# A change to a kernel

A Trainium2 kernel in raw Bass. Each change is traced through the code before it is run; then its result is given, and at the end why.

## The inputs

The reference program's inputs, by name, type and shape:

~~~text
L0_attn_hidden_states: float32 [4, 256, 512]
L0_attn_q_a_w: float32 [512, 192]
L0_attn_q_a_norm_w: float32 [192]
L0_attn_q_b_w: float32 [192, 6144]
L0_attn_kv_a_w: float32 [512, 128]
L0_attn_kv_a_norm_w: float32 [64]
L0_attn_kv_b_w: float32 [64, 8192]
L0_attn_o_w: float32 [4096, 512]
L0_attn_idx_wq_w: float32 [512, 2048]
L0_attn_idx_wk_w: float32 [512, 128]
L0_attn_idx_weights_w: float32 [512, 16]
L0_ffn_lora_A: float32 [8, 16, 512]
L0_ffn_lora_B: float32 [8, 512, 16]
L0_ffn_W: float32 [512, 512]
L0_ffn_bias: float32 [512]
L0_ffn_lora_weights: float32 [8]
L1_attn_freqs_cos: float32 [1, 64]
L1_attn_freqs_sin: float32 [1, 64]
L1_attn_wq: float32 [4096, 512]
L1_attn_wk: float32 [1024, 512]
L1_attn_wv: float32 [1024, 512]
L1_attn_wo: float32 [512, 4096]
L1_attn_k_cache: float32 [128, 32, 8, 128]
L1_attn_v_cache: float32 [128, 32, 8, 128]
L1_attn_block_idx: int32 [16]
L1_ffn_w1: float32 [1376, 512]
L1_ffn_w2: float32 [1376, 512]
L1_ffn_w3: float32 [512, 1376]
~~~

## The kernel

This version passes the check below. Parts that the changes do not touch are left out, as marked.

~~~python
from contextlib import ExitStack
import numpy as np
import concourse.bass as bass
from concourse import mybir
F32 = mybir.dt.float32
F32R = mybir.dt.float32r
BF16 = mybir.dt.bfloat16
I32 = mybir.dt.int32
ALU = mybir.AluOpType
ACT = mybir.ActivationFunctionType
AX_X = mybir.AxisListType.X
P = 128
# ... lines 13 to 21 left out
IDX_H, IDX_D, TOPK = 16, 128, 128
SCALE0 = float(NOPE + ROPE) ** -0.5
THETA = 10000.0
PROJ = Q_RANK + KV_RANK + ROPE + IDX_D + IDX_H
G0 = 4
NG0 = H0 // G0
# ... lines 28 to 30 left out
NKV, HD, REP = 8, 128, 4
# ... lines 32 to 44 left out
                0.7229568362236023, 1.0], np.float32)
NF4_BOUNDS = (NF4[:-1] + NF4[1:]) * np.float32(0.5)
# ... lines 47 to 53 stand in the diff
    pass
def passes(pe, out, pairs, start=True, stop=True):
# ... lines 56 to 63 left out
class Norm:
    def __init__(self, c, ctx, name):
        self.c = c
        nc = c.nc
        sem = lambda n: c.sem(f"{name}_{n}")
# ... lines 69 to 72 left out
        sb = lambda n, s, d=F32: ctx.enter_context(nc.sbuf_tensor(f"{name}_{n}", s, d))
# ... lines 74 to 76 left out
    def vector(self, dve, after=lambda t: None):
        c, nc = self.c, self.c.nc
        for t in range(TT):
            nc.vector.bn_stats(self.stats[:, t, :], c.X[:, t, :]).then_inc(self.stats_done, 1)
        for t in range(TT):
            dve.wait_ge(self.stats_done, t + 1)
            nc.vector.bn_aggr(self.mv[:, t, :], self.stats[:, t, :]).then_inc(self.stats_chain, 1)
        dve.wait_ge(self.stats_chain, TT)
        ve, std, r0, a, rstd = (self.tmp[:, i, :] for i in range(5))
        nc.vector.tensor_scalar(ve, self.mv[:, :, 1], EPS, None, ALU.add).then_inc(self.var_ready, 1)
        dve.wait_ge(self.std_ready, 1)
        newton(nc, dve, self.rstd_chain, ve, std, r0, a, rstd)
        for t in range(TT):
            if t >= 2:
                dve.wait_ge(self.z_turned, t - 1)
            nc.vector.tensor_scalar(self.z[:, t % 2, :], c.X[:, t, :], self.mv[:, t, 0:1], rstd[:, t:t + 1],
                                    ALU.subtract, ALU.mult).then_inc(self.z_ready, 1)
            if t:
                self.low(dve, t - 1)
                after(t - 1)
        self.low(dve, TT - 1)
        after(TT - 1)
# ... lines 99 to 131 left out
def setup(c):
    nc = c.nc
    with ExitStack() as ctx:
        sb = lambda n, s, d=F32: ctx.enter_context(nc.sbuf_tensor(n, s, d))
        w_raw, la, lb, lw = sb("w_raw", [P, KT, D]), sb("lora_a", [P, D]), sb("lora_b", [P, D]), sb("lora_w", [P, 1])
        loaded, ident_made, scaled, merged = c.sem("su_loaded"), c.sem("su_ident"), c.sem("su_scaled"), c.sem("su_mm")
        summed, kept = c.sem("su_summed"), c.sem("su_kept")
        x_loaded = c.sem("su_x")
        with nc.Block() as block:
            @block.sync
            def _(sp):
                sp.dma_start(la[:, :], c.ins["lora_a"]).then_inc(loaded, 16)
                sp.dma_start(lb[:, :], c.ins["lora_b"]).then_inc(loaded, 16)
                sp.dma_start(lw[:, :], c.ins["lora_w"].unsqueeze(1).broadcast_to([LORA_N, LORA_R]).unsqueeze(2)
                             ).then_inc(loaded, 16)
                sp.dma_start(w_raw[:, :, :], c.ins["w0"].rearrange("(k p) n -> p k n", p=P)).then_inc(loaded, 16)
                sp.dma_start(c.X[:, :, :], c.ins["x"].rearrange("(t p) n -> p t n", p=P)).then_inc(x_loaded, 16)
                sp.dma_start(c.nf_bias[:, :], c.ins["nf_bias"].partition_broadcast(P)).then_inc(x_loaded, 16)
# ... lines 150 to 163 left out
            def _(dve):
                dve.wait_ge(loaded, 64)
# ... lines 166 to 171 left out
            def _(pe):
                pe.wait_ge(scaled, 1)
                for k in range(KT):
# ... lines 175 to 228 stand in the diff
                                              self.acc[:, j, :], ALU.min, ALU.add).then_inc(self.stepped, 1)
# ... lines 230 to 240 stand in the diff
        dve.wait_ge(self.prepared, n(1, 3))
        nc.vector.tensor_scalar(self.safe[:, :], self.amax[:, b, :], 1e-37, None, ALU.max).then_inc(self.prepared, 1)
        dve.wait_ge(self.prepared, n(2, 3))
# ... lines 244 to 250 stand in the diff
        wide = self.amax[:, j, :].unsqueeze(2).broadcast_to([P, NF_W // QB, QB])
        acc = self.blocks(self.acc[:, j, :])
        dve.wait_ge(self.stepped, g.count(self.SLOTS, self.STEPS * (j + 1) + self.RING))
        nc.vector.tensor_tensor(acc, acc, wide, ALU.mult).then_inc(self.finished, 1)
def turn_weights(c):
    nc = c.nc
    with ExitStack() as ctx:
        sb = lambda n, s, d=F32: ctx.enter_context(nc.sbuf_tensor(n, s, d))
        rows, w3c, out = sb("tw_rows", [P, 2, D]), sb("tw_w3", [P, KT, P]), sb("tw_out", [P, 3, D])
        loaded, turned, copied, stored = c.sem("tw_loaded"), c.sem("tw_turned"), c.sem("tw_copied"), c.sem("tw_stored")
        with nc.Block() as block:
            @block.sync
            def _(sp):
                def load(i):
                    sp.wait_ge(turned, i + 1)
                    w12 = c.dq[:, NF_W:NF_W + NF_W3].rearrange("p (m n) -> p m n", m=2)
                    sp.dma_start(rows[:, :, :], w12[:, :, bass.ds(i * D, D)]).then_inc(loaded, 16)
                    for k in range(KT):
                        sp.dma_start(w3c[:, k, :], c.dq[:, bass.ds(i * P + (NF_W + NF_W3 + k * FH), P)]
                                     ).then_inc(loaded, 16)
                def keep(i):
                    sp.wait_ge(copied, i * 3 + 3)
                    sp.dma_start(c.wd[bass.ds(i, 1), :, :].rearrange("o p n -> (o p) n"),
                                 out[:, :, :].rearrange("p m n -> p (m n)")).then_inc(stored, 16)
                sp.sem_inc(stored, 16)
                load(0)
                with sp.Fori(0, FC - 1) as i:
                    load(i + 1)
                    keep(i)
                keep(FC - 1)
                sp.wait_ge(stored, 16 * FC + 16)
            @block.tensor
            def _(pe):
                pe.sem_inc(turned, 1)
                with pe.Fori(0, FC) as i:
                    pe.wait_ge(loaded, i * 80 + 80)
                    pe.wait_ge(stored, i * 16 + 16)
# ... lines 288 to 293 left out
            def _(act):
                with act.Fori(0, FC) as i:
                    act.wait_ge(turned, i + 2)
                    act.wait_ge(stored, i * 16 + 16)
# ... lines 298 to 300 left out
            def _(dve):
                with dve.Fori(0, FC) as i:
                    dve.wait_ge(turned, i + 2)
                    dve.wait_ge(stored, i * 16 + 16)
                    nc.vector.tensor_copy(out[:, 2, :].rearrange("p (t q e) -> p t e q", t=2, e=2),
                                          c.bank(2).rearrange("p (t e q) -> p t e q", t=2, e=2)).then_inc(copied, 1)
def ffn0(c, name, beside=None):
    nc = c.nc
    with ExitStack() as ctx:
        norm = Norm(c, ctx, name)
        product, biased, added = c.sem(f"{name}_product"), c.sem(f"{name}_biased"), c.sem(f"{name}_added")
        sb = lambda n, s, d=F32: ctx.enter_context(nc.sbuf_tensor(f"{name}_{n}", s, d))
# ... lines 313 to 315 left out
        job = beside(c, ctx) if beside else None
        with nc.Block() as block:
            @block.sync
            def _(sp):
                sp.dma_start(w[:, :, :], c.w0.rearrange("(k p) n -> p k n", p=P)).then_inc(w_loaded, 16)
                sp.dma_start(bias[:, :], c.ins["bias"].partition_broadcast(P)).then_inc(bias_loaded, 16)
# ... lines 322 to 369 left out
def ffn1(c, name):
    nc = c.nc
    HALF = T // 2
    with ExitStack() as ctx:
        norm = Norm(c, ctx, name)
        sb = lambda n, s, d=F32: ctx.enter_context(nc.sbuf_tensor(f"{name}_{n}", s, d))
# ... lines 376 to 379 left out
        sem = lambda n: c.sem(f"{name}_{n}")
# ... lines 381 to 389 left out
        def chunks(eng, f, half):
# ... lines 391 to 396 left out
        def ahead(first, eng, second, first_end=None, second_end=None):
# ... lines 398 to 407 left out
        with nc.Block() as block:
            @block.sync
            def _(sp):
                def load(n, par, half):
                    src = c.wd[bass.ds(n - half * FC, 1), :, :].rearrange("o p (m n) -> (o p) m n", m=3)
                    sp.wait_ge(in_lo, n + 1)
                    sp.dma_start(raw[:, par, 0:2, :], src[:, 0:2, :]).then_inc(in_loaded[par], 16)
                    sp.wait_ge(out_lo, n + 1)
                    sp.dma_start(raw[:, par, 2, :], src[:, 2, :]).then_inc(out_loaded[par], 16)
# ... lines 417 to 472 left out
            def _(act):
# ... lines 474 to 477 left out
                def in_high(n, par, nth):
                    act.wait_ge(in_loaded[par], nth * 16 + 16)
                    act.wait_ge(gated, n + 1)
                    nc.scalar.activation(wh[:, par, 0:2, :], raw[:, par, 0:2, :], ACT.Copy).then_inc(in_hi, 1)
                def out_high(n, par, nth):
                    act.wait_ge(out_loaded[par], nth * 16 + 16)
# ... lines 484 to 521 left out
def latents(c):
    nc = c.nc
    with ExitStack() as ctx:
        norm = Norm(c, ctx, "lt_norm")
        sb = lambda n, s, d=F32: ctx.enter_context(nc.sbuf_tensor(f"lt_{n}", s, d))
        sem = lambda n: c.sem(f"lt_{n}")
# ... lines 528 to 535 left out
        turned_part, u_ready, u_turned, u_hi, u_lo = sem("part"), sem("u"), sem("u_turned"), sem("u_hi"), sem("u_lo")
        v_base, v_hi, iw_done = sem("v"), sem("v_hi"), sem("iw")
        KV0, KP0, IK0, IW0 = Q_RANK, Q_RANK + KV_RANK, Q_RANK + KV_RANK + ROPE, PROJ - IDX_H
        with nc.Block() as block:
# ... lines 540 to 551 left out
            def _(sp):
                sp.dma_start(w[:, :, :], c.ins["proj"].rearrange("(k p) n -> p k n", p=P)).then_inc(w_loaded, 16)
                sp.dma_start(qw[:, :], c.ins["q_norm"].partition_broadcast(P)).then_inc(tables, 16)
                sp.dma_start(kw[:, :], c.ins["kv_norm"].partition_broadcast(P)).then_inc(tables, 16)
                sp.dma_start(cos[:, :, :], c.ins["key_cos"].rearrange("(h p) n -> p h n", p=P)).then_inc(tables, 16)
                sp.dma_start(sin[:, :, :], c.ins["key_sin"].rearrange("(h p) n -> p h n", p=P)).then_inc(tables, 16)
# ... lines 558 to 609 left out
            def _(dve):
# ... lines 611 to 623 left out
                nc.vector.tensor_scalar(c.IW[:, :, :], pj[:, :, IW0:PROJ], float(IDX_H) ** -0.5, float(IDX_D) ** -0.5,
# ... lines 625 to 663 left out
def indexer(c):
    nc = c.nc
    with ExitStack() as ctx:
        sb = lambda n, s, d=F32: ctx.enter_context(nc.sbuf_tensor(f"ix_{n}", s, d))
        sem = lambda n: c.sem(f"ix_{n}")
# ... lines 669 to 674 left out
        loaded = [sem("loaded0"), sem("loaded1")]
        w_hi, w_lo, q_done, q_hi, q_lo = ( sem("w_hi"), sem("w_lo"), sem("q"), sem("q_hi"),
                                                  sem("q_lo"))
# ... lines 678 to 688 stand in the diff
                def load(n, par, nth):
                    sp.wait_ge(w_lo, n + 1)
                    sp.dma_start(raw[:, par, :, :], c.ins["idx_wq"].rearrange("(k p) n -> p k n", p=P)
                                 [:, :, bass.ds(n * IDX_D, IDX_D)]).then_inc(loaded[par], 16)
                heads(sp, load)
            @block.gpsimd
            def _(pool):
# ... lines 696 to 700 left out
                def w_low(n, par, nth):
# ... lines 702 to 704 left out
                heads(pool, w_low)
                pool.wait_ge(summed, IDX_H * B + 2 * B)
# ... lines 707 to 709 left out
            def _(pe):
                pe.sem_inc(q_done, 2)
                def head(n, par):
                    pe.wait_ge(w_lo, n + 3)
                    pe.wait_ge(q_lo, n + 1)
                    pairs = []
                    for k in range(KT):
                        z = [x[:, k, :].rearrange("p (b s) -> p b s", b=B)[:, :, P:S] for x in (c.ZH, c.ZL)]
                        pairs += three(wh[:, par, k, :], wl[:, par, k, :], *z)
                    passes(pe, c.bank(par), pairs).then_inc(q_done, 1)
                def score_of(n, par):
                    pe.wait_ge(q_lo, n + 3)
                    pe.wait_ge(relued, n + 1)
                    for b in range(B):
                        q = [x[:, par, b * P:(b + 1) * P] for x in (qh, ql)]
                        k = [x[:, b * S:(b + 1) * S] for x in (c.IKH, c.IKL)]
# ... lines 726 to 739 stand in the diff
                    act.wait_ge(scored, n + 3)
# ... lines 741 to 747 stand in the diff
                dve.sem_inc(scored, 2)
                dve.sem_inc(summed, 2 * B)
                nc.vector.memset(score[:, :, :], 0.0).then_inc(found_zero := sem("score_zero"), 1)
                dve.wait_ge(found_zero, 1)
                def head(n, par, nth):
                    dve.wait_ge(q_hi, n + 1)
                    dve.wait_ge(scored, n + 1)
                    nc.vector.tensor_tensor(ql[:, par, :], c.bank(par), f32(qh[:, par, :]), ALU.subtract).then_inc(q_lo, 1)
                    dve.wait_ge(relued, n + 3)
                    for b in range(B):
                        dve.wait_ge(summed, n * B + (B + 1 + b))
# ... lines 759 to 765 stand in the diff
                dve.sem_inc(replaced, B)
                with dve.Fori(0, TOPK // 8) as r:
# ... lines 768 to 781 left out
def attention0(c):
# ... lines 783 to 785 left out
    NQ = 2 * G0
    HALF = T // 2
    with ExitStack() as ctx:
        sb = lambda n, s, d=F32: ctx.enter_context(nc.sbuf_tensor(f"a0_{n}", s, d))
        sem = lambda n: c.sem(f"a0_{n}")
# ... lines 791 to 813 left out
        tables, loaded, absorbed, values_in = sem("tables"), sem("loaded"), sem("absorbed"), sem("values")
# ... lines 815 to 820 left out
                                                      sem("o_lo"))
        projected, added, w_part = sem("projected"), sem("added"), sem("w_part")
# ... lines 823 to 831 stand in the diff
            def _(sp):
                sp.dma_start(cosq[pe_rows, :], c.ins["query_cos"]).then_inc(tables, 16)
                sp.dma_start(sinq[pe_rows, :], c.ins["query_sin"]).then_inc(tables, 16)
                with sp.Fori(0, NG0) as g:
# ... lines 836 to 838 left out
                    sp.dma_start(raw[:, :], c.ins["group0"][bass.ds(g, 1), :, :].rearrange("o p n -> (o p) n")
                                 ).then_inc(loaded, 16)
            @block.gpsimd
            def _(pool):
# ... lines 843 to 845 left out
                with pool.Fori(0, NG0) as g:
                    for k in range(NQ):
                        n, par = g * NQ + k, k % 2
# ... lines 849 to 860 left out
                    pool.wait_ge(q_full, g * NQ + (NQ + 2))
# ... lines 862 to 867 left out
            def _(pe):
# ... lines 869 to 874 left out
                def scores(g, u):
                    (b, pr) = place(u)
                    n = g * NU + u
                    if b == 0:
                        pe.wait_ge(q_lo, g * NQ + (2 + NQ // NPR * (pr + 1)))
                    if u < 2:
                        for read in (q_plain, q_cos, q_swap):
                            pe.wait_ge(read, g * NQ + NQ)
# ... lines 883 to 922 left out
                with pe.Fori(0, NG0) as g:
                    pe.wait_ge(loaded, g * 16 + 16)
# ... lines 925 to 936 left out
                    for k in range(NQ):
# ... lines 938 to 941 left out
                        if k >= 4:
                            pe.wait_ge(q_cos, g * NQ + (k - 3))
                            pe.wait_ge(q_swap, g * NQ + (k - 3))
                            pe.wait_ge(q_plain, g * NQ + (k - 3))
# ... lines 946 to 967 left out
            @block.scalar
            def _(act):
# ... lines 970 to 976 stand in the diff
                    act.wait_ge(q_prod, g * NQ + 1)
                    absw = PR.rearrange("p (h c n) -> p h c n", h=G0, c=2)
                    for part, src in ((slice(0, 64), absw), (slice(64, 128), qpe)):
                        nc.scalar.activation(w1h[:, :, part], src[:, :, 0, :], ACT.Copy).then_inc(w_hi, 1)
                        nc.scalar.activation(w2[0:64, :, part], src[0:64, :, 1, :], ACT.Copy).then_inc(w_hi, 1)
                        nc.scalar.activation(w2t[64:128, :, part], src[64:128, :, 1, :], ACT.Copy).then_inc(w_hi, 1)
# ... lines 983 to 986 left out
                    def q_high(k):
                        act.wait_ge(q_full, g * NQ + (k + 3))
                        act.wait_ge(q_plain, g * NQ + (k + 1))
# ... lines 990 to 994 left out
                    for k in range(NQ):
                        act.wait_ge(q_prod, g * NQ + (k + 2))
                        act.wait_ge(q_lo, g * NQ + (k + 1))
                        nc.scalar.activation(qf[0:64, k % 2, :], slot((k + 2) % 4)[0:64, :], ACT.Copy, scale=SCALE0
                                             ).then_inc(q_plain, 1)
# ... lines 1000 to 1006 stand in the diff
                        act.wait_ge(maxed, n + 1)
                        act.wait_ge(turned, n + 1)
# ... lines 1009 to 1027 left out
                    for u in range(NU):
# ... lines 1029 to 1037 left out
                        if u:
                            r_copy(u - 1)
# ... lines 1040 to 1053 stand in the diff
                dve.sem_inc(q_lo, 2)
                dve.sem_inc(w_part, 1)
                dve.sem_inc(recd, 2)
                dve.sem_inc(pt_lo, 1)
# ... lines 1058 to 1064 stand in the diff
                    dve.wait_ge(w_hi, g * 6 + 6)
                    for part, src in ((slice(0, 64), absw), (slice(64, 128), qpe)):
                        nc.vector.tensor_tensor(w1l[:, :, part], src[:, :, 0, :], f32(w1h[:, :, part]), ALU.subtract
                                                ).then_inc(raw_read, 1)
                        last = nc.vector.tensor_tensor(w2[64:128, :, part], src[64:128, :, 1, :],
                                                       f32(w2t[64:128, :, part]), ALU.subtract)
# ... lines 1071 to 1077 left out
                    def q_low(k):
                        h, half = k // 2, k % 2
                        toks = slice(half * HALF, (half + 1) * HALF)
                        dve.wait_ge(q_hi, g * NQ + (k + 1))
                        nc.vector.tensor_tensor(ql[:, h, toks], qf[:, k % 2, :], f32(qh[:, h, toks]), ALU.subtract
                                                ).then_inc(q_lo, 1)
                    for k in range(NQ):
                        n, par = g * NQ + k, k % 2
# ... lines 1086 to 1091 left out
                                                ).then_inc(q_cos, 1)
                        nc.vector.stream_shuffle(sw[pe_rows, par, :], bank[pe_rows, :], SWAP16).then_inc(q_swap, 1)
# ... lines 1094 to 1102 stand in the diff
                        dve.wait_ge(scored, n + 2)
                        dve.wait_ge(exped, n * 4 + 4)
# ... lines 1105 to 1113 left out
                    for u in range(NU):
# ... lines 1115 to 1126 left out
                        nc.vector.tensor_tensor(flat(p0l[:, s, :, :]), PT0, flat(f32(p0h[:, s, :, :])), ALU.subtract
                                                ).then_inc(pt_lo, 1)
# ... lines 1129 to 1147 stand in the diff
    def copy(sp):
        sp.dma_start(idx[:, :], c.ins["block_idx"].unsqueeze(0)).then_inc(listed, 16)
        sp.wait_ge(listed, 16)
        with sp.Fori(0, NSEL) as i:
            blk = sp.value_load(idx[0:1, bass.ds(i, 1)], min_val=0, max_val=NBLK - 1)
            for src, dst in ((c.ins["k_cache"], c.ks), (c.ins["v_cache"], c.vs)):
                sp.dma_start(dst[bass.ds(i * BLOCK, BLOCK), :],
                             src[bass.ds(blk, 1), :, :].rearrange("o r n -> (o r) n")).then_inc(copied, 16)
        sp.wait_ge(copied, 32 * NSEL)
    return copy
class Group:
    def __init__(self, i, off):
        self.i, self.off = i, off
    def count(self, per, more):
        const = self.off * per + more
        return const if self.i is None else self.i * per + const
    def later(self, n=1):
        return Group(self.i, self.off + n)
    def row(self):
        return self.count(1, 0)
    def is_(self, n):
        return self.i is None and self.off == n
def at_least(eng, sem, value):
    if not isinstance(value, int) or value > 0:
        eng.wait_ge(sem, value)
def attention1(c):
# ... lines 1174 to 1181 left out
    with ExitStack() as ctx:
        norm = Norm(c, ctx, "n1")
        sb = lambda n, s, d=F32: ctx.enter_context(nc.sbuf_tensor(f"a1_{n}", s, d))
        sem = lambda n: c.sem(f"a1_{n}")
# ... lines 1186 to 1227 left out
        for h in range(REP):
            for v in range(TT):
                for item in items_at(Group(None, 1), h, v):
# ... lines 1231 to 1234 left out
        def nth(g, item, h):
# ... lines 1236 to 1238 left out
        def query_item(g, h, half):
            if h == 0:
                if g.is_(0):
                    return FIRST_ITEMS - 2 + half
                return nth(g.later(-1), ("query", 0, half), 3)
            return nth(g, ("query", h, half), h - 1)
        def output_item(g, h, t):
            return nth(g, ("output", h // 2, t), h)
        def key_item(g, what):
            if g.is_(0):
                return [("keys", 0, 0), ("kv", 0, 0), ("kv", 0, 1), ("keys", 0, 1)].index(what)
            return nth(g.later(-1), what, 3)
# ... lines 1251 to 1258 left out
        tile = lambda g, h, v, more=0: g.count(NT, h * TT + v + more)
        unit = lambda g, h, v, more=0: g.count(NUN, h * NUH + v // 2 + more)
# ... lines 1261 to 1269 left out
        def walk(eng, step):
            for v in range(TT):
                step(Group(None, 0), 0, v)
            with eng.Fori(0, LAST) as i:
                for off, h in ((0, 1), (0, 2), (0, 3), (1, 0)):
                    for v in range(TT):
                        step(Group(i, off), h, v)
            for h in range(1, REP):
                for v in range(TT):
                    step(Group(None, LAST), h, v)
        with nc.Block() as block:
            @block.sync
            def _(sp):
                def load_w(g):
                    at_least(sp, w_lo, g.count(KT, 0))
                    sp.dma_start(raw[:, :, :], c.ins["group1"].rearrange("g (k p) n -> g p k n", p=P)
                                 [bass.ds(g.row(), 1), :, :, :].rearrange("o p k n -> (o p) k n")).then_inc(w_loaded, 16)
# ... lines 1287 to 1293 left out
                def load_wo(g, pair):
                    at_least(sp, wo_lo, g.count(2, pair))
                    sp.dma_start(raw_o[:, :, :], c.ins["wo1"].rearrange("(h p) n -> p h n", p=P)
                                 [:, bass.ds(g.count(REP, 2 * pair), 2), :]).then_inc(wo_loaded, 16)
# ... lines 1298 to 1304 left out
                sp.dma_start(fc[:, :], c.ins["cos1"].partition_broadcast(P)).then_inc(tables, 16)
                sp.dma_start(fs[:, :], c.ins["sin1"].partition_broadcast(P)).then_inc(tables, 16)
# ... lines 1307 to 1358 left out
            def _(pe):
# ... lines 1360 to 1424 left out
                def work(g, item, n):
                    kind, a, part = item
# ... lines 1427 to 1438 left out
                    else:
                        pair = g.count(2, a)
                        pe.wait_ge(wo_lo, pair)
                        pe.wait_ge(o_lo, g.count(NUN, 2 * NUH * a - NUH + part // 2 + 1))
# ... lines 1443 to 1487 left out
            def _(act):
# ... lines 1489 to 1512 left out
                def take(g, h, item, n):
                    kind, a, part = item
# ... lines 1515 to 1517 left out
                    if kind == "query":
                        head = g.count(REP, a)
# ... lines 1520 to 1540 left out
                def split_w(g, k):
                    act.wait_ge(rotated, g.count(2 * KT, 2 * k + 2))
                    if not g.is_(0):
                        act.wait_ge(work_done, through(query_item(g.later(-1), 3, 1)))
                    nc.scalar.activation(wh[:, k, :], raw[:, k, :], ACT.Copy).then_inc(w_hi, 1)
                def step(g, h, v):
# ... lines 1547 to 1563 left out
                    if early:
                        take(owner, h, early, nth(g, early, h))
                    if v % 2 and begun(g, h, v, 5):
                        o_high(*unit_before(g, h, v, 5))
                    if h == 2 and v >= 6 and not g.is_(LAST):
                        for k in range(2):
                            split_w(g.later(), 2 * (v - 6) + k)
# ... lines 1571 to 1575 left out
                zero_g = Group(None, 0)
# ... lines 1577 to 1579 left out
                for k in range(KT):
                    split_w(zero_g, k)
# ... lines 1582 to 1589 left out
                last_g = Group(None, LAST)
# ... lines 1591 to 1594 left out
            def _(dve):
                def max_of(g, h, v):
                    n, s = lambda more: tile(g, h, v, more), v % 2
                    dve.wait_ge(scored, n(1))
                    at_least(dve, exped, n(-1))
                    nc.vector.tensor_reduce(nmax[:, s:s + 1], c.psum[:, 2 * s:2 * s + 2, 0:HK],
                                            mybir.AxisListType.XY, ALU.max, negate=True).then_inc(maxed, 1)
                def recip(g, h, v):
                    dve.wait_ge(exped, tile(g, h, v, 1))
                    at_least(dve, turned, tile(g, h, v, -1))
                    nc.vector.reciprocal(rec[:, v % 4:v % 4 + 1], den[:, v % 2:v % 2 + 1]).then_inc(recd, 1)
                def low(g, h, v):
                    m, cols = (v // 2) % 2, slice((v % 2) * P, (v % 2 + 1) * P)
                    dve.wait_ge(pt_hi, tile(g, h, v, 1))
                    at_least(dve, r_copied, unit(g, h, v))
                    nc.vector.tensor_tensor(key_tiles(pl[:, m, :, cols]), turned_banks, f32(key_tiles(ph[:, m, :, cols])),
                                            ALU.subtract).then_inc(pt_lo, 1)
                def output(g, h, m):
                    n = lambda more: unit(g, h, 2 * m, more)
                    dve.wait_ge(pv_done, n(1))
                    dve.wait_ge(r_copied, n(1))
                    at_least(dve, o_lo, n(-1))
                    nc.vector.tensor_tensor(ot[:, m % 2, :], PO, rs[:, :], ALU.mult).then_inc(ot_done, 1)
                def take(g, item, n):
                    kind, a, part = item
                    if kind == "query":
                        toks = slice(part * HALF, (part + 1) * HALF)
                        dve.wait_ge(q_hi, g.count(2 * REP, 2 * a + part + 1))
                        nc.vector.scalar_tensor_tensor(ql[:, a % 2, toks], WORK, SCALE1, f32(qh[:, a % 2, toks]),
                                                       ALU.mult, ALU.subtract).then_inc(work_read, 1)
                    elif kind == "output":
                        add(part, WORK, n)
# ... lines 1627 to 1635 left out
                def step(g, h, v):
# ... lines 1637 to 1640 left out
                    if begun(g, h, v, 1) and (h, v) != (1, 0):
                        pg, phd, pv = (g, h, v - 1) if v else ((g, h - 1, TT - 1) if h else (g.later(-1), 3, TT - 1))
                        _, late = items_at(pg, phd, pv)
                        if late:
                            take(pg.later() if phd == 3 else pg, late, nth(pg, late, phd))
# ... lines 1646 to 1654 left out
                    if early:
                        take(owner, early, nth(g, early, h))
                    if (h, v) == (0, TT - 1) and late:
                        take(g, late, nth(g, late, h))
                zero_g = Group(None, 0)
# ... lines 1660 to 1666 left out
                last_g = Group(None, LAST)
# ... lines 1668 to 1672 left out
def store(c):
    nc = c.nc
    stored = c.sem("stored")
    with nc.Block() as block:
        @block.sync
        def _(sp):
            sp.dma_start(c.out.rearrange("(t p) n -> p t n", p=P), c.X[:, :, :]).then_inc(stored, 16)
            sp.wait_ge(stored, 16)
def macaron(nc, ins, out):
    c = Chip()
    c.nc, c.ins, c.out = nc, ins, out
    with ExitStack() as whole:
        c.sems = []
        c.sem = lambda n: c.sems.append(nc.alloc_semaphore(name=n)) or c.sems[-1]
        sb = lambda ctx, n, s, d=F32: ctx.enter_context(nc.sbuf_tensor(n, s, d))
# ... lines 1688 to 1692 left out
        c.dq = dram("dequantised", (P, (NF_PARTS + 1) * NF_W))
# ... lines 1694 to 1697 left out
        with ExitStack() as ctx:
            c.ident_bf, c.zero_bf = sb(ctx, "ident_bf", [P, P], BF16), sb(ctx, "zero_bf", [P, D], BF16)
            c.nf_bias = sb(ctx, "nf_bias", [P, len(NF4_STEPS)])
            setup(c)
            with ExitStack() as l0:
                c.UH, c.UL = sb(l0, "UH", [P, 3, T], F32R), sb(l0, "UL", [P, 3, T], F32R)
# ... lines 1704 to 1709 stand in the diff
                    ffn0(c, "f0", beside=gather)
                    latents(c)
# ... lines 1712 to 1715 left out
            with ExitStack() as l0:
                c.ZH, c.ZL = sb(l0, "ZH1", [P, KT, T], F32R), sb(l0, "ZL1", [P, KT, T], F32R)
# ... lines 1718 to 1727 left out
        store(c)
# ... lines 1729 to 1750 left out
def lay_out(a):
# ... lines 1752 to 1771 left out
    heads = lambda w: w.reshape(NG0, G0, P, -1).transpose(0, 2, 1, 3).reshape(NG0, P, -1)
    qn = heads(twice(qb[:, :, :NOPE]).transpose(1, 2, 0))
    kk = heads(kvb[:, :, :NOPE].transpose(1, 2, 0))
    kv = heads(kvb[:, :, NOPE:].transpose(1, 2, 0))
    ow = heads(np_("L0_attn_o_w").reshape(H0, VD, D))
    pe = twice(rope_order(qb[:, :, NOPE:])).reshape(2, P, NG0, G0, ROPE).transpose(2, 1, 3, 0, 4).reshape(NG0, P, -1)
# ... lines 1778 to 1787 left out
    out["nf"] = np.zeros((P, (NF_PARTS + 2) * NF_W), w3.dtype)
    for at, w in ((NF_W1, rows(np_("L1_ffn_w1"))), (NF_W2, rows(np_("L1_ffn_w2"))), (NF_W3, w3)):
        w = w.reshape(P, -1)
        out["nf"][:, at:at + w.shape[1]] = w
    return {n: np.ascontiguousarray(x) for n, x in out.items()}
def kernel(**inputs):
# ... lines 1794 to 1797 left out
    ins = {n[3:]: nc.dram_tensor(n, x.shape, mybir.dt.from_np(x.dtype), kind="ExternalInput").ap()
           for n, x in arrays.items()}
    out = nc.dram_tensor("out", (T, D), F32, kind="ExternalOutput").ap()
    macaron(nc, ins, out)
    r = _run(nc, [arrays], core_ids=[0])
    return r.results[0]["out"].reshape(B, S, D)
~~~

## The check

Each version is built for the chip and then run in the instruction-level simulator with its race detector on. The run must end, and the outputs must be finite and agree with the reference within bounds. A version can fail by a data race, a semaphore race, a deadlock, NaN or inf, wrong values, a read of memory that it has not written, or a refusal by the build. The simulator fills memory that was never written with NaN and refuses most reads of bytes that still belong to an earlier tile.

## Change 1, to the kernel above

~~~diff
--- before.py
+++ after.py
@@ -47,7 +47,8 @@
 NF4_STEPS = NF4[1:] - NF4[:-1]
 STEEP = 2.0 ** 60
 NF_W1, NF_W2, NF_W3 = 0, FC * D, 2 * FC * D
-NF_PARTS = 3 * NG0
+NF_BESIDE = IDX_H // 4
+NF_PARTS = 2 * (NF_BESIDE + NG0)
 NF_W = -(-(NF_W3 + 4 * FH) // (NF_PARTS * QB)) * QB
 SWAP16 = [(i + 16) % 32 for i in range(32)]
 class Chip:
@@ -175,54 +176,59 @@
                     pe.matmul(c.bank(k), la[:, k * P:(k + 1) * P], lb[:, :], start=True, stop=True).then_inc(merged, 1)
 class Dequant:
     STEPS = len(NF4_STEPS)
-    SLOTS = 3 * STEPS
+    SLOTS = 2 * STEPS
     RING = 5
     def __init__(self, c, ctx):
         self.c = c
         nc, nb = c.nc, NF_W // QB
         sb = lambda n, s: ctx.enter_context(nc.sbuf_tensor(f"dq_{n}", s, F32))
         sem = lambda n: c.sem(f"dq_{n}")
-        self.v, self.acc = sb("v", [P, 3, NF_W]), sb("acc", [P, 3, NF_W])
+        self.v, self.acc = sb("v", [P, 2, NF_W]), sb("acc", [P, 2, NF_W])
         self.rel = ctx.enter_context(nc.sbuf_tensor("dq_rel", [P, self.RING, NF_W], BF16))
-        self.amax, self.safe, self.inv = sb("amax", [P, 3, nb]), sb("safe", [P, nb]), sb("inv", [P, nb])
-        self.loaded, self.stored = [sem(f"loaded{j}") for j in range(3)], [sem(f"stored{j}") for j in range(3)]
+        self.amax, self.safe, self.inv = sb("amax", [P, 2, nb]), sb("safe", [P, nb]), sb("inv", [P, nb])
+        self.loaded, self.stored = [sem(f"loaded{j}") for j in range(2)], [sem(f"stored{j}") for j in range(2)]
         self.prepared, self.v_ready, self.acc_ready = sem("prepared"), sem("v_ready"), sem("acc_ready")
         self.rel_ready, self.stepped, self.finished = sem("rel_ready"), sem("stepped"), sem("finished")
     def load(self, act, g, j):
-        act.wait_ge(self.rel_ready, g.count(self.SLOTS, self.STEPS * max(j - 2, 0) + 1))
-        act.dma_start(self.v[:, j % 3, :], self.c.ins["nf"][:, bass.ds(g.count(3 * NF_W, j * NF_W), NF_W)]
-                      ).then_inc(self.loaded[j % 3], 16)
+        at_least(act, self.rel_ready, g.count(self.SLOTS, self.STEPS * (j - 1) + 1))
+        act.dma_start(self.v[:, j % 2, :], self.c.ins["nf"][:, bass.ds(g.count(2 * NF_W, j * NF_W), NF_W)]
+                      ).then_inc(self.loaded[j % 2], 16)
     def store(self, act, g, j):
-        act.wait_ge(self.finished, g.count(3, j + 4))
-        act.dma_start(self.c.dq[:, bass.ds(g.count(3 * NF_W, (j + 1) * NF_W), NF_W)], self.acc[:, j % 3, :]
-                      ).then_inc(self.stored[j % 3], 16)
+        act.wait_ge(self.finished, g.count(2, j + 3))
+        act.dma_start(self.c.dq[:, bass.ds(g.count(2 * NF_W, (j + 1) * NF_W), NF_W)], self.acc[:, j % 2, :]
+                      ).then_inc(self.stored[j % 2], 16)
     def scalar_begin(self, act):
         act.sem_inc(self.rel_ready, 1)
-        for j in range(2):
-            act.sem_inc(self.stored[j], 16)
-            self.load(act, Group(None, 0), j)
+        act.sem_inc(self.stored[0], 16)
+        self.load(act, Group(None, 0), 0)
+    def scalar_end(self, act):
+        groups = NF_BESIDE + NG0
+        self.store(act, Group(None, groups), -1)
+        act.wait_ge(self.stored[0], 16 * groups + 16)
+        act.wait_ge(self.stored[1], 16 * groups + 16)
+        act.wait_ge(self.loaded[0], 16 * groups + 16)
     def scalar(self, act, g, slot):
         if slot >= self.SLOTS:
             return
         j, s = divmod(slot, self.STEPS)
         if s == 0:
-            self.load(act, g, j + 2)
-            act.wait_ge(self.v_ready, g.count(3, j + 1))
-        if s == 8:
+            self.load(act, g, j + 1)
+            act.wait_ge(self.v_ready, g.count(2, j + 1))
+        if s == (3, 6)[j]:
             self.store(act, g, j - 1)
         act.wait_ge(self.stepped, g.count(self.SLOTS, slot + 1))
         self.c.nc.scalar.activation(self.rel[:, s % self.RING, :], self.v[:, j, :], ACT.Relu,
                                     bias=self.c.nf_bias[:, s:s + 1], scale=STEEP).then_inc(self.rel_ready, 1)
     def vector_begin(self, dve):
         dve.sem_inc(self.stepped, self.RING)
-        self.c.nc.vector.memset(self.acc[:, 2, :], 0.0).then_inc(self.finished, 3)
+        self.c.nc.vector.memset(self.acc[:, 1, :], 0.0).then_inc(self.finished, 2)
         self.prepare(dve, Group(None, 0), 0)
     def vector(self, dve, g, slot):
         if slot >= self.SLOTS:
             return
         j, s = divmod(slot, self.STEPS)
         if s == 0:
-            dve.wait_ge(self.acc_ready, g.count(3, j + 1))
+            dve.wait_ge(self.acc_ready, g.count(2, j + 1))
         dve.wait_ge(self.stepped, g.count(self.SLOTS, slot + self.RING))
         dve.wait_ge(self.rel_ready, g.count(self.SLOTS, slot + 2))
         self.c.nc.vector.scalar_tensor_tensor(self.acc[:, j, :], self.rel[:, s % self.RING, :], float(NF4_STEPS[s]),
@@ -230,11 +236,11 @@
     def blocks(self, ap):
         return ap.rearrange("p (b n) -> p b n", n=QB)
     def prepare(self, dve, g, j):
-        nc, b = self.c.nc, j % 3
-        n = lambda more, per=1: g.count(3 * per, j * per + more)
+        nc, b = self.c.nc, j % 2
+        n = lambda more, per=1: g.count(2 * per, j * per + more)
         wide = lambda ap: ap.unsqueeze(2).broadcast_to([P, NF_W // QB, QB])
         v = self.blocks(self.v[:, b, :])
-        dve.wait_ge(self.loaded[b], g.count(16, 16 * (j // 3 + 1)))
+        dve.wait_ge(self.loaded[b], g.count(16, 16 * (j // 2 + 1)))
         dve.wait_ge(self.finished, n(1))
         nc.vector.tensor_reduce(self.amax[:, b, :], v, AX_X, ALU.max, apply_absolute_value=True
                                 ).then_inc(self.prepared, 1)
@@ -244,7 +250,7 @@
         nc.vector.reciprocal(self.inv[:, :], self.safe[:, :]).then_inc(self.prepared, 1)
         dve.wait_ge(self.prepared, n(3, 3))
         nc.vector.tensor_tensor(v, v, wide(self.inv[:, :]), ALU.mult).then_inc(self.v_ready, 1)
-        dve.wait_ge(self.stored[b], g.count(16, 16 * (j // 3 + 1)))
+        dve.wait_ge(self.stored[b], g.count(16, 16 * (j // 2 + 1)))
         nc.vector.memset(self.acc[:, b, :], float(NF4[0])).then_inc(self.acc_ready, 1)
     def finish(self, dve, g, j):
         nc = self.c.nc
@@ -678,11 +684,16 @@
         scored, relued, summed = sem("scored"), sem("relu"), sem("summed")
         step = sem("step")
         base, masked, found, replaced, compared = sem("base"), sem("masked"), sem("found"), sem("replaced"), sem("same")
-        pairs_of_heads = IDX_H // 2
-        def heads(eng, f):
-            with eng.Fori(0, pairs_of_heads) as i:
-                for e in range(2):
-                    f(i * 2 + e, e, i)
+        def heads(eng, f, also=lambda g, e: None):
+            with eng.Fori(0, NF_BESIDE) as i:
+                for e in range(4):
+                    f(i * 4 + e, e % 2, i * 2 + e // 2)
+                    also(Group(i, 0), e)
+        def dequantise(part, eng):
+            def slots(g, e):
+                for slot_ in range(8 * e, 8 * e + 8):
+                    part(eng, g, slot_)
+            return slots
         with nc.Block() as block:
             @block.sync
             def _(sp):
@@ -726,14 +737,22 @@
                         out = c.bank(2 + 2 * par + b // 2)[:, (b % 2) * S:(b % 2 + 1) * S]
                         last = passes(pe, out, three(*q, *k))
                     last.then_inc(scored, 1)
-                heads(pe, lambda n, par, nth: (head(n, par), score_of(n, par)))
+                head(0, 0)
+                with pe.Fori(0, IDX_H // 2 - 1) as i:
+                    for e in range(2):
+                        head(i * 2 + (e + 1), 1 - e)
+                        score_of(i * 2 + e, e)
+                head(IDX_H - 1, 1)
+                score_of(IDX_H - 2, 0)
+                score_of(IDX_H - 1, 1)
             @block.scalar
             def _(act):
                 act.sem_inc(relued, 2)
-                def head(n, par, nth):
+                def split_w(n, par, nth):
                     act.wait_ge(loaded[par], nth * 16 + 16)
                     act.wait_ge(q_done, n + 1)
                     nc.scalar.activation(wh[:, par, :, :], raw[:, par, :, :], ACT.Copy).then_inc(w_hi, 1)
+                def head(n, par):
                     act.wait_ge(q_done, n + 3)
                     act.wait_ge(scored, n + 1)
                     nc.scalar.activation(qh[:, par, :], c.bank(par), ACT.Copy).then_inc(q_hi, 1)
@@ -741,7 +760,19 @@
                     act.wait_ge(summed, n * B + 1)
                     nc.scalar.activation(relu[:, par, :, :].rearrange("p b s -> p (b s)"),
                                          c.banks(2 + 2 * par, 2), ACT.Relu).then_inc(relued, 1)
-                heads(act, head)
+                c.dequant.scalar_begin(act)
+                also = dequantise(c.dequant.scalar, act)
+                split_w(0, 0, 0)
+                with act.Fori(0, NF_BESIDE - 1) as i:
+                    for e in range(4):
+                        split_w(i * 4 + (e + 1), 1 - e % 2, i * 2 + (e + 1) // 2)
+                        head(i * 4 + e, e % 2)
+                        also(Group(i, 0), e)
+                for n in range(IDX_H - 4, IDX_H):
+                    if n + 1 < IDX_H:
+                        split_w(n + 1, 1 - n % 2, (n + 1) // 2)
+                    head(n, n % 2)
+                    also(Group(None, NF_BESIDE - 1), n % 4)
             @block.vector
             def _(dve):
                 dve.sem_inc(q_lo, 2)
@@ -759,7 +790,14 @@
                         nc.vector.scalar_tensor_tensor(score[:, b, :], relu[:, par, b, :],
                                                        c.IW[:, 2 * b + 1, bass.ds(n, 1)], score[:, b, :],
                                                        ALU.mult, ALU.add).then_inc(summed, 1)
-                heads(dve, head)
+                c.dequant.vector_begin(dve)
+                def also(g, e):
+                    dequantise(c.dequant.vector, dve)(g, e)
+                    if e in (0, 2):
+                        c.dequant.prepare(dve, g, 1 + e // 2)
+                    else:
+                        c.dequant.finish(dve, g, e // 2)
+                heads(dve, head, also)
                 dve.wait_ge(base, 1)
                 nc.vector.tensor_copy(score[:, :, :], work[:, :, :]).then_inc(base, 1)
                 dve.wait_ge(base, 2)
@@ -823,9 +861,9 @@
         slot = lambda k: c.bank(k)
         PT0, PT1, PO, PR = c.bank(4), c.bank(5), c.bank(6), c.bank(7)
         pe_rows = slice(64, 128)
-        beside = Dequant(c, ctx)
-        product_slots = lambda k: range(2 * k, 2 * k + 2)
-        unit_slots = lambda u: range(2 * NQ + 4 * u, 2 * NQ + 4 * u + 4)
+        beside = c.dequant
+        product_slots = lambda k: range(k, k + 1)
+        unit_slots = lambda u: range(NQ + 3 * u, NQ + 3 * u + 3)
         place = lambda u: (u % B, u // B)
         with nc.Block() as block:
             @block.sync
@@ -970,7 +1008,6 @@
                 act.sem_inc(r_copied, 1)
                 act.sem_inc(exped, 8)
                 act.sem_inc(o_hi, 1)
-                beside.scalar_begin(act)
                 act.wait_ge(tables, 32)
                 with act.Fori(0, NG0) as g:
                     act.wait_ge(absorbed, g * 2 + 2)
@@ -1000,7 +1037,7 @@
                         if k:
                             q_high(k - 1)
                         for slot_ in product_slots(k):
-                            beside.scalar(act, Group(g, 0), slot_)
+                            beside.scalar(act, Group(g, NF_BESIDE), slot_)
                     q_high(NQ - 1)
                     def exps(u):
                         n, s = g * NU + u, u % 2
@@ -1040,14 +1077,11 @@
                         if u >= 2:
                             o_high(u - 2)
                         for slot_ in unit_slots(u):
-                            beside.scalar(act, Group(g, 0), slot_)
+                            beside.scalar(act, Group(g, NF_BESIDE), slot_)
                     r_copy(NU - 1)
                     o_high(NU - 2)
                     o_high(NU - 1)
-                beside.store(act, Group(None, NG0), -1)
-                for j in range(3):
-                    act.wait_ge(beside.stored[j], 16 * NG0 + 16)
-                    act.wait_ge(beside.loaded[j], 16 * NG0 + (16 if j < 2 else 0))
+                beside.scalar_end(act)
             @block.vector
             def _(dve):
                 dve.sem_inc(raw_read, 1)
@@ -1058,7 +1092,6 @@
                 dve.sem_inc(ot_done, 1)
                 dve.sem_inc(added, 1)
                 dve.sem_inc(scored, 1)
-                beside.vector_begin(dve)
                 dve.wait_ge(tables, 32)
                 with dve.Fori(0, NG0) as g:
                     absw = PR.rearrange("p (h c n) -> p h c n", h=G0, c=2)
@@ -1094,9 +1127,7 @@
                         if k:
                             q_low(k - 1)
                             for slot_ in product_slots(k - 1):
-                                beside.vector(dve, Group(g, 0), slot_)
-                        if k == 4:
-                            beside.prepare(dve, Group(g, 0), 1)
+                                beside.vector(dve, Group(g, NF_BESIDE), slot_)
                     q_low(NQ - 1)
                     def maxes(u):
                         n, s = g * NU + u, u % 2
@@ -1129,19 +1160,19 @@
                         if u >= 2:
                             outputs(u - 2)
                         for slot_ in unit_slots(u - 1) if u else product_slots(NQ - 1):
-                            beside.vector(dve, Group(g, 0), slot_)
-                        if u in (0, 4):
-                            beside.finish(dve, Group(g, 0), u // 4)
-                        if u in (2, 5):
-                            beside.prepare(dve, Group(g, 0), 2 + u // 5)
+                            beside.vector(dve, Group(g, NF_BESIDE), slot_)
+                        if u == 3:
+                            beside.finish(dve, Group(g, NF_BESIDE), 0)
+                        if u in (0, 6):
+                            beside.prepare(dve, Group(g, NF_BESIDE), 1 + u // 6)
                     outputs(NU - 2)
                     outputs(NU - 1)
                     for t in range(TT):
                         dve.wait_ge(projected, g * TT + (t + 2))
                         nc.vector.tensor_tensor(c.X[:, t, :], slot(t % 4), c.X[:, t, :], ALU.add).then_inc(added, 1)
                     for slot_ in unit_slots(NU - 1):
-                        beside.vector(dve, Group(g, 0), slot_)
-                    beside.finish(dve, Group(g, 0), 2)
+                        beside.vector(dve, Group(g, NF_BESIDE), slot_)
+                    beside.finish(dve, Group(g, NF_BESIDE), 1)
 def gather(c, ctx):
     idx = ctx.enter_context(c.nc.sbuf_tensor("ga_idx", [1, NSEL], I32))
     listed, copied = c.sem("ga_listed"), c.sem("ga_copied")
@@ -1704,6 +1735,7 @@
                 c.V = sb(l0, "V", [P, TT, 192])
                 c.VH, c.VL = sb(l0, "VH", [P, TT, 192], F32R), sb(l0, "VL", [P, TT, 192], F32R)
                 c.IW, c.mask = sb(l0, "IW", [P, TT, IDX_H]), sb(l0, "mask", [P, B, 2, S], BF16)
+                c.dequant = Dequant(c, l0)
                 with ExitStack() as z:
                     c.ZH, c.ZL = sb(z, "ZH0", [P, KT, T], F32R), sb(z, "ZL0", [P, KT, T], F32R)
                     c.IKH, c.IKL = sb(z, "IKH", [P, T], F32R), sb(z, "IKL", [P, T], F32R)
~~~

### Trace

1. The diff, hunk by hunk.
- Constants: `NF_BESIDE = 4`, and `NF_PARTS` becomes `2 * (NF_BESIDE + NG0)`.
- `Dequant`: two buffers and `SLOTS = 30` replace three and 45. Touched: `v`, `acc`, `amax`, `loaded`, `stored`, the wait values, and a new `scalar_end`.
- `indexer` helpers: `heads` runs 4 trips of 4 heads with an `also` hook, and `dequantise` runs 8 slots per head.
- `indexer` PE: head n+1 is issued before score n.
- `indexer` ACT: `split_w` is separated and runs one head ahead; dequantise slots are added.
- `indexer` DVE: slots, `prepare` and `finish` follow each head.
- `attention0`: uses `c.dequant`, 1 slot per product and 3 per unit, groups offset by 4; the begin calls are removed.
- `macaron`: `Dequant(c, l0)` is made before ZH0.

2. Indices of the heads. The ACT loop has `i` = 0..2. It issues `split_w(i * 4 + (e + 1), 1 - e % 2, i * 2 + (e + 1) // 2)`. For i=0, e=0 this is head 1, par 1, nth 0; for e=1 head 2, par 0, nth 1; for i=2, e=3 head 12, par 0, nth 6. The tail gives splits 13, 14, 15 with nth 6, 7, 7. Each equals n//2. PE: heads 0, then 1..14, then 15; scores 0..13, then 14 on par 0 and 15 on par 1. All 16 occur once.

3. Does PE's reordering overwrite a bank still being read? Head n+1 waits `q_lo, n+2`; the initial 2 makes that the subtraction of head n-1, the previous user of that bank. That subtraction follows `q_hi`, so ACT's read is finished too. Score n waits `relued, n+1`, so relu n-2 has left banks 2+2*par. `split_w(n+1)` waits `q_done, n+2`, so head n-1 has read `wh`, and that head had waited for the pool's low part through `w_lo`. No conflict remains.

4. Can the reorder deadlock? Score n follows head n+1, which needs `w_lo` n+4 and hence `split_w(n+1)`. ACT issues that before `head(n)`, whose `scored, n+3` wait needs score n. Score n also needs DVE's low part n, which comes after DVE's slots for head n-1; ACT's slots for n-1 precede `split_w(n+1)`. The pool's own waits in `w_low` are left out. The printed order gives no cycle.

5. Dequantise in the first indexer group. `STEPS` is 15, as `divmod` with old slots 0..47 over 45 agrees. `scalar_begin` gives `rel_ready` 1, `stored[0]` 16, and loads part 0: `at_least` gets 15*(-1)+1 = -14 and emits no wait. DVE's memset sets `finished` to 2. `prepare(0)` needs `loaded[0]` 16, `finished` 1, `stored[0]` 16: all arrive. `v_ready` becomes 1, `acc_ready` 1.
 - e=0: ACT slot 0 loads part 1 into `v[1]`; slot 3 stores part -1, `acc[1]` zeros, needing `finished` 2. DVE runs slots 0..7, then `prepare(1)`: `loaded[1]` 16, `finished` 2, `stored[1]` 16 from slot 3's store. `stored[1]` has no initial increment and needs none.
 - e=1: slot 15 loads part 2 into `v[0]` after `rel_ready` 16, meaning all 15 relus of part 0 completed, and needs `v_ready` 2. DVE slot 15 has `acc_ready` 2. Then `finish(0)`: `stepped` 20 = 5+15; `finished` 3.
 - e=2: ACT slot 21 stores part 0, needs `finished` 3. DVE `prepare(2)`: `loaded[0]` 32, `finished` 3, `stored[0]` 32. Slot 21 itself needs `stepped` 22, DVE slots 0..16, available before `prepare(2)`.
 - e=3: slots 24..29 run; 30 and 31 return. `finish(1)` needs `stepped` 35; `finished` 4.

6. Next group, g=1: slot 0 needs `v_ready` 3, given by `prepare(2)`, and load part 1 waits `rel_ready` 31. Slot 3 needs `finished` 4. ACT slot 30 overall needs `stepped` 31, DVE slot 25 done. Consistent. Last indexer trip: DVE uses `i`=3, ACT uses `Group(None, 3)`; `count` gives the same numbers. Every load and store issued there has been waited on by a `prepare` before DVE leaves, so none hangs over the block's end.

7. Could one `loaded` or `stored` semaphore have two DMAs in flight? The Trainium skill's DMA page warns that a shared semaphore can then be met by a mix of partial increments. The next load of `v[0]` follows relus that follow `v_ready`, which follows the wait on the former load. The next store of `acc[1]` follows `finish`, after a `prepare` that waited the former store. One in flight each.

8. Scratch reuse on DVE: may `inv` be rewritten while the prior multiply reads it? DVE slots of the later part wait `rel_ready`, whose relu waited `v_ready` from that multiply. `prepare(g,2)` comes after slot 15 in both stages, and `prepare(g,1)` comes after slot 0, whose relu needed the previous `v_ready`. `amax[b]` is protected by `finished` n(1).

9. Attention. `NQ` is 8. `bank(par)` with B*(S-P) columns and the two-S halves fit B=4, S=256, hence 8 units at two head pairs. Slots: products 0..7, units 8..31, covering 30. DVE: `prepare(1)` at u=0 after slot 7; `finish(0)` at u=3 after slots 14..16, with slot 14 done; slot 15 has `acc_ready`. `prepare(2)` at u=6 after slot 25; it needs the load of ACT slot 15 (unit 2) and the store of slot 21 (unit 4). That store needs `finish(0)` from DVE u=3. `finish(1)` follows slots 29..31.
 Does ACT run too far ahead? Its last slot of unit u, 10+3u, needs DVE slot 5+3u, the first in DVE's iteration u; the old last slot 4u+19 needed 4u+14, also inside DVE's iteration u. ACT's k=3 store in the next group waits for `finish(1)` after DVE's `projected` waits, which depend on PE work whose ACT parts, `o_high(NU - 1)`, precede it. No cycle in the printed lines.

10. End: groups = 4+NG0. `scalar_end` stores part -1 of that group after `finished` 2*groups+2. `stored[0]` totals 16+16*groups, `stored[1]` 16*groups+16, `loaded[0]` 16*groups+16. All equal the waits.

11. DRAM bounds: the last load is part `NF_PARTS`, inside the `NF_PARTS + 2` columns and zero-filled; `safe` is floored at 1e-37, so no inf. The last store is at `NF_PARTS*NF_W`, inside `NF_PARTS + 1`. Part j lands at (j+1)*NF_W, and `turn_weights` reads from `NF_W`. Values keep their place.

12. Space: `Dequant` falls from 34 to 26 bytes per `NF_W` column, plus the small block tables, but now lives beside ZH0, ZL0 and the locals of `ffn0`, `latents` and `indexer`. Those sizes are largely left out, so the total cannot be formed. `nf_bias` is in the outer scope, loaded in `setup`, so ACT's earlier use reads written data.

13. Forecast: a pass. The riskiest new access is DVE's `prepare(2)` on `v[0]` while ACT still works on the group; `load`'s `rel_ready` wait and the `loaded[0]` wait close it. The remaining doubt is the SBUF total in `latents` and unseen pool lines.

Verdict before the run: it passes the check (chance of passing: 82 in 100).

### Result

The version passed the check.

## Why change 1 passed

A near version deadlocked:

~~~text
DeadlockException: Deadlock detected!
simulate(): machine quiescent with 6 timeline(s) still parked — deadlock:
  Core 0: PE waits for PL, PL waits for ACT, ACT waits for PE.
  The program has branches, so an instruction said to be still to come may never run.
  Core 0: PE is stuck at I-1104 (RegisterAlu, just before kernel.py:59): ix_w_lo (Sem167) is 3 and must be >= 4. PL I-1057 (TensorTensor, kernel.py:714) adds 1 on each pass of its loop, and PL is stuck in that loop at I-1061; 3 more instructions would add to it.
[cut]
~~~

From that version to this one:

~~~diff
--- before.py
+++ after.py
@@ -749,8 +749,9 @@
             def _(act):
                 act.sem_inc(relued, 2)
-                def head(n, par, nth):
+                def split_w(n, par, nth):
                     act.wait_ge(loaded[par], nth * 16 + 16)
                     act.wait_ge(q_done, n + 1)
                     nc.scalar.activation(wh[:, par, :, :], raw[:, par, :, :], ACT.Copy).then_inc(w_hi, 1)
+                def head(n, par):
                     act.wait_ge(q_done, n + 3)
                     act.wait_ge(scored, n + 1)
@@ -761,5 +762,16 @@
                                          c.banks(2 + 2 * par, 2), ACT.Relu).then_inc(relued, 1)
                 c.dequant.scalar_begin(act)
-                heads(act, head, dequantise(c.dequant.scalar, act))
+                also = dequantise(c.dequant.scalar, act)
+                split_w(0, 0, 0)
+                with act.Fori(0, NF_BESIDE - 1) as i:
+                    for e in range(4):
+                        split_w(i * 4 + (e + 1), 1 - e % 2, i * 2 + (e + 1) // 2)
+                        head(i * 4 + e, e % 2)
+                        also(Group(i, 0), e)
+                for n in range(IDX_H - 4, IDX_H):
+                    if n + 1 < IDX_H:
+                        split_w(n + 1, 1 - n % 2, (n + 1) // 2)
+                    head(n, n % 2)
+                    also(Group(None, NF_BESIDE - 1), n % 4)
             @block.vector
             def _(dve):
~~~

The easiest place to break was the indexer's new PE order. PE now issues `head(i * 2 + (e + 1), 1 - e)` before `score_of(i * 2 + e, e)`, so score 0 stands behind head 1, whose `pe.wait_ge(w_lo, n + 3)` needs 4.

In the near version ACT kept both halves in one `head`. ACT's head 0 ends by needing `scored` 3 (`act.wait_ge(scored, n + 3)`, with 2 given by `dve.sem_inc(scored, 2)`). That third count is score 0. The split of head 1, which feeds the Pool's low part, came only afterwards. The message shows this ring: PE waits for PL, PL for ACT, ACT for PE, and `ix_w_lo` "is 3 and must be >= 4". ACT's exact wait is cut from the message; it is likely that `scored` wait.

Here `split_w(0, 0, 0)` comes first, and each trip issues `split_w(i * 4 + (e + 1), ...)` before `head(i * 4 + e, e % 2)`. The split waits only for the load and `q_done` n+2 for head n+1, which means head n-1 and no score. The deciding rule comes from the code and the message: a wait must not stand ahead, on its own queue, of the work that its signaller needs.

On a chip. No chip run of this version is shown, and a pass in the simulator leaves that open.

The trace in hindsight. The forecast was right. Step 4 decided it: score n follows head n+1, which "needs `w_lo` n+4 and hence `split_w(n+1)`", and ACT issues that split before `head(n)`, whose `scored` wait needs score n. The near version's message confirms this dependency. One detail of step 9 is false at u = 0: DVE slot 5 + 3u is then slot 5, which DVE runs among its products at k = 6 and not first in its iteration 0. It comes earlier than the step says, so the conclusion stands. 

Step 4 rested on left-out `w_low` waits, step 9 on left-out attention lines, and step 12 formed no SBUF total. The pass settles these for the build and simulator: the space fits and no cycle exists. Step 13 names `prepare(2)` on `v[0]` as the riskiest access, while the near run shows that the split order was the more fragile point; step 4 had already closed it.

To carry over. When one engine's loop is software-pipelined so that the next item is issued before the current one is finished, check that every engine feeding the next item issues that feed before its own wait on the current item's result.
